# A change to a kernel

A Trainium2 kernel in raw Bass. Each change is traced through the code before it is run; then its result is given, and at the end why.

## The inputs

From the reference program:

~~~python
kernel_name = 'mk_conv_preact_d2_conv_nchw64_r2_66e8d2'
~~~

The reference program's inputs, by name, type and shape:

~~~text
x: float32 [16, 32, 64, 64]
L0_conv_w: float32 [32, 32, 3, 3]
L0_conv_b: float32 [32]
L0_conv_w_child: float32 [32, 32, 3, 3]
L0_conv_b_child: float32 [32]
L0_conv_gate: float32 [1]
L1_conv_dictionary: float32 [512, 256]
~~~

## The kernel

This version passes the check below. Parts that the changes do not touch are left out, as marked.

~~~python
import numpy as np
import concourse.bass as bass
import concourse.mybir as mybir
from contextlib import ExitStack
F32 = mybir.dt.float32
BF16 = mybir.dt.bfloat16
U32 = mybir.dt.uint32
ALU = mybir.AluOpType
ACT = mybir.ActivationFunctionType
AX = mybir.AxisListType
def build_program(nc, x_in, w_in, b_in, wc_in, bc_in, gate_in, dict_in, out):
    IMAGES, C, H, W = x_in.shape
    P = 128
    ATOM_DIM, ATOMS = dict_in.shape
    PATCH = 4
    GR = H // PATCH
    PIX = GR * W
    PAD_W = W + 2
    STEPS = 5
    IMG_R = 4
    ROUNDS = IMAGES // IMG_R
    TILES = 4
    CHUNKS = ATOMS // P
    TAPS = 9
    HALF = PIX // 2
    GN_EPS = 1e-5
    DIAG_EPS = 1e-5
    SCALE_EPS = 1e-5
    NORM_EPS = 1e-10
    JUNK = 6
    ctx = ExitStack()
    with ctx:
        def sb(name, shape, dt=F32):
            return ctx.enter_context(nc.sbuf_tensor(name, shape, dt))
        def sem(name):
            return ctx.enter_context(nc.semaphore(name))
        gram_dram = nc.dram_tensor("gram", [ATOMS, ATOMS], F32, kind="Internal").ap()
        ident = sb("ident", [P, P])
# ... lines 39 to 50 left out
        d_sb = sb("d_sb", [P, PATCH, ATOMS])
        d_t = sb("d_t", [P, CHUNKS, PATCH, P])
        xa = sb("xa", [P, IMG_R, GR + 1, PAD_W])
        sum_x = sb("sum_x", [P, 2, IMG_R])
        sum_1 = sb("sum_1", [P, 3, IMG_R])
        gn = sb("gn", [P, 2, 12, IMG_R])
        xb = sb("xb", [P, 2, GR, PAD_W])
        x1 = sb("x1", [P, IMAGES, PIX])
# ... lines 59 to 86 left out
        picked = sb("picked", [P, 2, 2, STEPS, ATOMS])
        coef_t = sb("coef_t", [P, CHUNKS, 2 * P])
        spare = picked[:, :, :, :, :].rearrange("p a b j n -> p (a b) (j n)")
        w_raw = spare[:, 0, 0:2 * C * TAPS].rearrange("p (i n) -> p i n", i=2)
        w_tmp = spare[:, 1, 0:3 * C * TAPS].rearrange("p (i n) -> p i n", i=3)
        d_tmp = x1[:, IMAGES - 1, :].rearrange("p (c a) -> p c a", a=ATOMS)
        d_norm = x1[:, IMAGES - 2, :].rearrange("p (c a) -> p c a", a=ATOMS)
        w_t = spare[:, 2, 0:TAPS * C].rearrange("p (t c) -> p t c", c=C)
        gram = coef_t[:, :, :]
        unread = z[:, 0:2, :].rearrange("p m n -> p (m n)").bitcast(BF16)[:, 0:3 * (GR + 1) * W].rearrange(
            "p (a g w) -> p a g w", a=3, w=W)
        iota_i = junk[:, 0:2, :].rearrange("p a n -> p (a n)").bitcast(U32)
        h = [ctx.enter_context(nc.psum_tensor(f"h{s}", [P, TILES, ATOMS], F32)) for s in range(2)]
        conv_ps = ctx.enter_context(nc.psum_tensor("conv_ps", [P, 2, HALF], F32))
        back_ps = [ctx.enter_context(nc.psum_tensor(f"back_ps{b}", [P, 2, 2 * P], F32)) for b in range(2)]
# ... lines 102 to 113 left out
        d_root = sem("d_root")
        d_ready = sem("d_ready")
        d_t_ps = sem("d_t_ps")
        d_t_done = sem("d_t_done")
        gram_ps = sem("gram_ps")
        gram_sb_done = sem("gram_sb_done")
        gram_stored = sem("gram_stored")
        xa_loaded = [sem(f"xa_loaded{m}") for m in range(IMG_R)]
        xb_loaded = [sem(f"xb_loaded{m}") for m in range(2)]
        x_stats = sem("x_stats")
        x_stats_ps = sem("x_stats_ps")
        x_var = sem("x_var")
        x_root = sem("x_root")
        x_params = sem("x_params")
        x_normed = sem("x_normed")
        w_mid_ready = sem("w_mid_ready")
        conv_done = sem("conv_done")
        x1_done = sem("x1_done")
        y_stats = sem("y_stats")
        y_stats_ps = sem("y_stats_ps")
        y_var = sem("y_var")
        y_root = sem("y_root")
        y_params = sem("y_params")
        z_done = sem("z_done")
        h_ready = [sem(f"h_ready{s}") for s in range(2)]
        score_ready = [sem(f"score_ready{s}") for s in range(2)]
        idx_ready = [sem(f"idx_ready{s}") for s in range(2)]
        rows_in = [[sem(f"rows_in{s}_{j}") for j in range(STEPS - 1)] for s in range(2)]
        dx_ready = [sem(f"dx_ready{s}") for s in range(2)]
        diag_ready = [sem(f"diag_ready{s}") for s in range(2)]
        h_read = [sem(f"h_read{s}") for s in range(2)]
        picked_ready = sem("picked_ready")
        coef_ready = sem("coef_ready")
        coef_t_ps = sem("coef_t_ps")
        coef_t_done = sem("coef_t_done")
        recon_ps = sem("recon_ps")
        y_done = sem("y_done")
        y_stored = sem("y_stored")
        dve_step = sem("dve_step")
        pool_step = sem("pool_step")
        act_step = sem("act_step")
        block = ctx.enter_context(nc.Block())
        held = {eng: sem(f"held_{name}") for name, eng in (('pool', nc.gpsimd), ('pe', nc.tensor), ('act', nc.scalar), ('dve', nc.vector))}
        def hold(eng, signal, value):
            eng.wait_ge(signal, value)
            eng.sem_inc(held[eng], 1)
        @block.sync
        def _(sp):
            def rows_by_group(image):
                return image.rearrange("c (g q) w -> q c g w", q=PATCH)
            def source(n):
                return x_in[n] if isinstance(n, int) else x_in[bass.ds(n, 1)].rearrange("a c r w -> (a c) r w")
            first = slice(0, 3 * C)
            last = slice(3 * C, 4 * C)
            def load_a(n, m):
                src = source(n)
                sp.dma_start(xa[first, m, 0:GR, 1:W + 1],
                             rows_by_group(src)[0:3]).then_inc(xa_loaded[m], 16)
                sp.dma_start(xa[last, m, 1:GR + 1, 1:W + 1], src[:, PATCH - 1:H:PATCH, :]).then_inc(xa_loaded[m], 16)
            def load_b(n, m):
                src = source(n)
                sp.dma_start(xb[first, m % 2, 0:GR, 1:W + 1],
                             rows_by_group(src)[1:4]).then_inc(xb_loaded[m % 2], 16)
                sp.dma_start(xb[last, m % 2, 0:GR - 1, 1:W + 1], src[:, PATCH:H:PATCH, :]).then_inc(xb_loaded[m % 2], 16)
            def for_all_groups(t):
                return t.rearrange("(a o) n -> a o n", a=1).to_broadcast([PATCH, C, t.shape[1]])
            sp.dma_start(gate[:, 0:1], gate_in.rearrange("(a b) -> a b", a=1).to_broadcast([P, 1])).then_inc(gate_loaded, 16)
            load_a(0, 0)
            for i, (w_d, b_d) in enumerate([(w_in, b_in), (wc_in, bc_in)]):
                sp.dma_start(w_raw[:, i, :],
                             for_all_groups(w_d.rearrange("o i a b -> o (i a b)"))).then_inc(w_loaded, 16)
                sp.dma_start(b_raw[:, i:i + 1],
                             for_all_groups(b_d.rearrange("(o i) -> o i", i=1))).then_inc(w_loaded, 16)
            load_a(1, 1)
            d_view = dict_in.rearrange("(c r x) a -> r c (x a)", r=PATCH, x=PATCH)
            for q in range(PATCH):
                sp.dma_start(d_sb[q * C:(q + 1) * C, :, :].rearrange("p x a -> p (x a)"), d_view[q]).then_inc(d_loaded, 16)
            load_a(2, 2)
            load_a(3, 3)
            load_b(0, 0)
            load_b(1, 1)
            sp.wait_ge(gram_sb_done, 1)
            sp.dma_start(gram_dram.rearrange("(k p) a -> p k a", p=P), gram[:, :, :]).then_inc(gram_stored, 16)
            def loads_ahead(f, more=True):
                for m in range(IMG_R):
                    n = IMG_R * f + m
                    if more or m + 2 < IMG_R:
                        sp.wait_ge(conv_done, 2 * n + 2)
                        load_b(n + 2, m)
                    if more:
                        load_a(n + IMG_R, m)
            def store(r, m):
                n = IMG_R * r + m
                sp.wait_ge(y_done, 2 * n + 4)
                dst = out[n] if isinstance(n, int) else out[bass.ds(n, 1)].rearrange("a c r w -> (a c) r w")
                src = x1[:, n, :] if isinstance(n, int) else x1[:, bass.ds(n, 1), :].rearrange("p a n -> p (a n)")
                sp.dma_start(rows_by_group(dst), src.rearrange("p (g w) -> p g w", w=W)).then_inc(y_stored, 16)
            def body(r, front, more, behind):
                if behind:
                    store(r - 1, 0)
                if front:
                    loads_ahead(r + 1, more)
                if behind:
                    for m in range(1, IMG_R):
                        store(r - 1, m)
            loads_ahead(0)
            body(0, True, True, False)
            with sp.Fori(1, ROUNDS - 2) as r:
                body(r, True, True, True)
            body(ROUNDS - 2, True, False, True)
            body(ROUNDS - 1, False, False, True)
            for m in range(IMG_R):
                store(ROUNDS - 1, m)
            sp.wait_ge(y_stored, 16 * IMAGES)
        @block.gpsimd
        def _(pool):
            n = 0
            def step(ins):
                nonlocal n
                n += 1
                ins.then_inc(pool_step, 1)
                pool.wait_ge(pool_step, n)
            step(nc.gpsimd.memset(ident[:, :], 0.0))
            step(nc.gpsimd.memset(same_channel[:, :], 0.0))
            step(nc.gpsimd.memset(center[:, :], 0.0))
            step(nc.gpsimd.memset(ones[:, :], 1.0))
            step(nc.gpsimd.iota(iota_i[:, :], pattern=[[1, ATOMS]], base=0, channel_multiplier=0))
            def put_ones(t, offset):
                step(nc.gpsimd.affine_select(out=t, in_=t, compare_op=ALU.not_equal, fill=1.0,
                                             base=-offset, pattern=[[1, t.shape[1]]], channel_multiplier=-1))
            put_ones(ident[:, :], 0)
            for q in range(1 - PATCH, PATCH):
                put_ones(same_channel[:, :], q * C)
            put_ones(center[:, 0:P // 2], 0)
            put_ones(center[:, P // 2:P], -C)
            nc.gpsimd.tensor_copy(iota[:, :], iota_i[:, :]).then_inc(const_done, 1)
            def gather(r, s, k):
                hold(pool, idx_ready[s], (STEPS - 1) * r + k + 1)
                for t in range(TILES):
                    pool.indirect_dma_start(out=rows[s][:, k, t, :], out_offset=None, in_=gram_dram[:, :],
                                            in_offset=bass.IndirectOffsetOnAxis(ap=idx_u[s][:, k, t:t + 1], axis=0)
                                            ).then_inc(rows_in[s][k], 16)
            pool.wait_ge(gram_stored, 16)
            pool_base = n
            def sum_picked(r, m):
                for t in range(2):
                    hold(pool, picked_ready, 2 * (IMG_R * r + m) + t + 1)
                    for j in range(1, STEPS):
                        last = nc.gpsimd.tensor_tensor(picked[:, m % 2, t, 0, :], picked[:, m % 2, t, 0, :],
                                                       picked[:, m % 2, t, j, :], ALU.add)
                        if j < STEPS - 1:
                            count = pool_base + 2 * (STEPS - 2) * (IMG_R * r + m) + (STEPS - 2) * t + j
                            last.then_inc(pool_step, 1)
                            hold(pool, pool_step, count)
                    last.then_inc(coef_ready, 1)
            def body(r, behind):
                for k in range(STEPS - 1):
                    for s in range(2):
                        gather(r, s, k)
                        if behind and (s, k) in sums_after:
                            sum_picked(r - 1, sums_after[s, k])
                sum_picked(r, 0)
# ... lines 276 to 281 left out
            sum_picked(ROUNDS - 1, 3)
        @block.tensor
        def _(pe):
            def mm(dst, lhs, rhs, start, stop, skip=False):
                return nc.tensor.matmul(dst, lhs, rhs, start=start, stop=stop, skip_group_check=skip)
            pe.sem_inc(coef_t_ps, 2)
            pe.wait_ge(const_done, 1)
            pe.wait_ge(w_sum_ready, 1)
            mm(conv_ps[:, 0, 0:2], ones[:, :], w_sum[:, :], True, True).then_inc(w_sum_ps, 1)
            pe.wait_ge(d_sq, 1)
            for c in range(PATCH):
                last = mm(conv_ps[:, 1, 0:ATOMS], ones[:, :], d_tmp[:, c, :], c == 0, c == PATCH - 1)
            last.then_inc(d_sq_ps, 1)
            def x_sums(f):
                pe.wait_ge(x_stats, 2 * IMG_R * (f + 1))
                mm(conv_ps[:, 0, 0:2 * IMG_R], same_channel[:, :], sum_x[:, :, :].rearrange("p a m -> p (a m)"),
                   True, True).then_inc(x_stats_ps, 1)
            pe.wait_ge(w_ready, 1)
            x_sums(0)
            pe.wait_ge(d_ready, 1)
            for k in range(CHUNKS):
                for c in range(PATCH):
                    last = nc.tensor.transpose(back_ps[k][:, c // 2, c % 2 * P:(c % 2 + 1) * P],
                                               d_sb[:, c, k * P:(k + 1) * P], ident[:, :])
            last.then_inc(d_t_ps, 1)
            for k in range(CHUNKS):
                for c in range(PATCH):
                    last = mm(h[0][:, 2 * k, :], d_sb[:, c, k * P:(k + 1) * P], d_sb[:, c, :], c == 0, c == PATCH - 1)
            last.then_inc(gram_ps, 1)
            def y_sums(f):
                pe.wait_ge(y_stats, IMG_R * (f + 1))
                mm(conv_ps[:, 0, 0:3 * IMG_R], same_channel[:, :], sum_1[:, :, :].rearrange("p a m -> p (a m)"),
                   True, True).then_inc(y_stats_ps, 1)
            def conv(f, m):
                n = IMG_R * f + m
                hold(pe, x_normed, n + 1)
                hold(pe, w_mid_ready, f + 1)
                for b in range(2):
                    if not (isinstance(f, int) and f == 0 and m == 0):
                        hold(pe, x1_done, 2 * n - 1 + b)
                    for i, kx in enumerate((0, 2, 1)):
                        wk = w_mid[:, m, :] if kx == 1 else w_taps[:, kx, :]
                        rows_ = slice(b * GR // 2, (b + 1) * GR // 2)
                        for half, src in enumerate((xa[:, m], xb[:, m % 2])):
                            part = slice(half * P // 2, (half + 1) * P // 2)
                            last = mm(conv_ps[part, b, :], wk[:, part], src[:, rows_, kx:kx + W], i == 0, i == 2, True)
                    last.then_inc(conv_done, 1)
            def correlate(f, s):
                pe.wait_ge(z_done, IMG_R * f + 2 * s + 2)
                if not (isinstance(f, int) and f == 0):
                    pe.wait_ge(h_read[s], STEPS * f)
                for t in range(TILES):
                    zt = z[:, 2 * s + t // 2, t % 2 * HALF:(t % 2 + 1) * HALF].rearrange("p (n c) -> p c n", c=PATCH)
                    for c in range(PATCH):
                        last = mm(h[s][:, t, :], zt[:, c, :], d_sb[:, c, :], t % 2 == 0 and c == 0, c == PATCH - 1, True)
                    if t % 2:
                        last.then_inc(h_ready[s], 1)
            def update(r, s, k):
                pe.wait_ge(rows_in[s][k], 16 * TILES * (r + 1))
                for t in range(TILES):
                    pe.wait_ge(diag_ready[s], TILES * (r * (STEPS - 1) + k) + t + 1)
                    for j in range(k + 1):
                        last = mm(h[s][:, t, :], diag[s][:, t, j, :], rows[s][:, j, t, :], False, j == k, True)
                    if t % 2:
                        last.then_inc(h_ready[s], 1)
            def coef_transposes(r, m):
                n = IMG_R * r + m
                pe.wait_ge(coef_ready, 2 * n + 2)
                pe.wait_ge(y_done, 2 * n + 2)
                for k in range(CHUNKS):
                    for t in range(2):
                        last = nc.tensor.transpose(back_ps[0][:, k, t * P:(t + 1) * P],
                                                   picked[:, m % 2, t, 0, k * P:(k + 1) * P], ident[:, :])
                last.then_inc(coef_t_ps, 1)
            def reconstruct(r, m):
                n = IMG_R * r + m
                pe.wait_ge(coef_t_done, n + 1)
                for half in (1, 0):
                    for c2 in range(2):
                        c = 2 * half + c2
                        if isinstance(n, int):
                            res = x1[:, n, c:PIX:PATCH]
                        else:
                            res = x1[:, bass.ds(n, 1), c:PIX:PATCH].rearrange("p a n -> p (a n)")
                        mm(back_ps[half][:, c2, :], ident[:, :], res, c2 == 0, False, True)
                        for k in range(CHUNKS):
                            last = mm(back_ps[half][:, c2, :], d_t[:, k, c, :], coef_t[:, k, :], False,
                                      k == CHUNKS - 1, True)
                    last.then_inc(recon_ps, 1)
            for m in range(IMG_R):
                conv(0, m)
            y_sums(0)
            pe.wait_ge(gram_sb_done, 1)
            pe.wait_ge(d_t_done, 1)
            correlate(0, 0)
            def body(r, front, behind):
                f = r + 1
                b = r - 1
                correlate(r, 1)
                if front:
                    x_sums(f)
                if behind:
                    coef_transposes(b, 0)
                    reconstruct(b, 0)
                update(r, 0, 0)
                update(r, 1, 0)
                if front:
                    conv(f, 0)
                update(r, 0, 1)
                if behind:
                    coef_transposes(b, 1)
                if front:
                    conv(f, 1)
                update(r, 1, 1)
                if front:
                    conv(f, 2)
                if behind:
                    reconstruct(b, 1)
                update(r, 0, 2)
                if front:
                    conv(f, 3)
                update(r, 1, 2)
                if front:
                    y_sums(f)
                update(r, 0, 3)
                if behind:
                    coef_transposes(b, 2)
                    reconstruct(b, 2)
                update(r, 1, 3)
                if behind:
                    coef_transposes(b, 3)
                    reconstruct(b, 3)
                if front:
                    correlate(f, 0)
            body(0, True, False)
            with pe.Fori(1, ROUNDS - 1) as r:
                body(r, True, True)
            body(ROUNDS - 1, False, True)
# ... lines 420 to 423 left out
        def _(act):
            act.wait_ge(gate_loaded, 16)
            nc.scalar.activation(gate[:, 1:2], gate[:, 0:1], ACT.Sigmoid).then_inc(gate_done, 1)
            def x_statistics(f, m):
                hold(act, xa_loaded[m], 16 * 2 * (f + 1))
                for i, func in enumerate((ACT.Copy, ACT.Square)):
                    n = 2 * m + i
                    if n >= 3:
                        hold(act, x_stats, 2 * IMG_R * f + n - 2)
                    nc.scalar.activation(unread[:, n % 3], xa[:, m, :, 1:W + 1], func,
                                         accum_out=sum_x[:, i, m:m + 1]).then_inc(x_stats, 1)
            def root(ready, done, which, f):
                act.wait_ge(ready, f + 1)
                nc.scalar.activation(gn[:, which, 5, :], gn[:, which, 4, :], ACT.Sqrt).then_inc(done, 1)
            def norm_x(f, m):
                if m == 0:
                    act.wait_ge(x_params, f + 1)
                act.wait_ge(xb_loaded[m % 2], 16 * 2 * (2 * f + m // 2 + 1))
                bias, scale = gn[:, 0, 9, m:m + 1], gn[:, 0, 8, m:m + 1]
                inner = slice(0, (PATCH - 1) * C)
                for part in (xa[:, m, 1:GR], xa[inner, m, 0:1], xb[:, m % 2, 0:GR - 1], xb[inner, m % 2, GR - 1:GR]):
                    n_part = part.shape[0]
                    last = nc.scalar.activation(part[:, :, 1:W + 1], part[:, :, 1:W + 1], ACT.Identity,
                                                bias=bias[0:n_part], scale=scale[0:n_part])
                last.then_inc(x_normed, 1)
            def image_of(t, n):
                return t[:, n, :] if isinstance(n, int) else t[:, bass.ds(n, 1), :].rearrange("p a n -> p (a n)")
            def out_conv(f, m):
                n = IMG_R * f + m
                hold(act, conv_done, 2 * n + 2)
                for b in range(2):
                    nc.scalar.activation(image_of(x1, n)[:, b * HALF:(b + 1) * HALF], conv_ps[:, b, :], ACT.Identity,
                                         bias=gn[:, 0, 10, m:m + 1], accum_out=sum_1[:, b, m:m + 1]).then_inc(x1_done, 1)
                hold(act, x1_done, 2 * n + 2)
                nc.scalar.activation(z[:, m, :], image_of(x1, n), ACT.Square, accum_out=sum_1[:, 2, m:m + 1]
                                     ).then_inc(y_stats, 1)
            def norm_y(f, m):
                n = IMG_R * f + m
                if m == 0:
                    hold(act, y_params, f + 1)
                nc.scalar.activation(z[:, m, :], image_of(x1, n), ACT.Identity,
                                     bias=gn[:, 1, 9, m:m + 1], scale=gn[:, 1, 8, m:m + 1]).then_inc(z_done, 1)
            def scores(r, s, k):
                for b in range(2):
                    act.wait_ge(h_ready[s], 2 * (STEPS * r + k) + b + 1)
                    if b == 0 and not (isinstance(r, int) and r == 0 and k == 0):
                        act.wait_ge(h_read[s], STEPS * r + k)
                    nc.scalar.activation(score[s][:, 2 * b:2 * b + 2, :], h[s][:, 2 * b:2 * b + 2, :], ACT.Abs
                                         ).then_inc(score_ready[s], 1)
            def diags(r, s, k):
                act.wait_ge(dx_ready[s], (STEPS - 1) * r + k + 1)
                if not (isinstance(r, int) and r == 0 and k == 0):
                    act.wait_ge(h_ready[s], 2 * (STEPS * r + k) + 2)
                for t in range(TILES):
                    for j in range(k + 1):
                        last = nc.scalar.activation(diag[s][:, t, j, :], ident[:, :], ACT.Copy, scale=dx[s][:, t, j:j + 1])
                    last.then_inc(diag_ready[s], 1)
            def copy_coef(r, m):
                n = IMG_R * r + m
                act.wait_ge(coef_t_ps, n + 3)
                nc.scalar.activation(coef_t[:, :, :], back_ps[0][:, :, :], ACT.Copy, scale=-1.0).then_inc(coef_t_done, 1)
            def out_back(r, m):
                n = IMG_R * r + m
                dst = image_of(x1, n).rearrange("p (n c) -> p c n", c=PATCH)
                for q, half in enumerate((1, 0)):
                    hold(act, recon_ps, 2 * n + q + 1)
                    nc.scalar.activation(dst[:, 2 * half:2 * half + 2, :], back_ps[half][:, :, :], ACT.Copy).then_inc(y_done, 1)
            act.sem_inc(y_done, 2)
            act.wait_ge(pads_zero, 1)
            x_statistics(0, 0)
            x_statistics(0, 1)
            act.wait_ge(d_loaded, 16 * PATCH)
            nc.scalar.activation(d_tmp[:, :, :], d_sb[:, :, :], ACT.Square).then_inc(d_sq, 1)
            x_statistics(0, 2)
            x_statistics(0, 3)
            act.wait_ge(d_nrm, 1)
            nc.scalar.activation(d_norm[:, 1, :], d_norm[:, 0, :], ACT.Sqrt).then_inc(d_root, 1)
            root(x_var, x_root, 0, 0)
            act.wait_ge(d_t_ps, 1)
            for k in range(CHUNKS):
                last = nc.scalar.activation(d_t[:, k, :, :].rearrange("p c n -> p (c n)"),
                                            back_ps[k][:, :, :].rearrange("p a n -> p (a n)"), ACT.Copy)
            last.then_inc(d_t_done, 1)
            norm_x(0, 0)
            norm_x(0, 1)
            for m in range(IMG_R):
                out_conv(0, m)
                if m + 2 < IMG_R:
                    norm_x(0, m + 2)
            root(y_var, y_root, 1, 0)
            for m in range(IMG_R):
                norm_y(0, m)
            scores(0, 0, 0)
            def body(r, front, behind):
                f = r + 1
                b = r - 1
                if front:
                    for m in range(IMG_R):
                        x_statistics(f, m)
                scores(r, 1, 0)
                if behind:
                    copy_coef(b, 0)
                if front:
                    root(x_var, x_root, 0, f)
                diags(r, 0, 0)
                if behind:
                    out_back(b, 0)
                if front:
                    norm_x(f, 0)
                scores(r, 0, 1)
                if front:
                    norm_x(f, 1)
                diags(r, 1, 0)
                scores(r, 1, 1)
                diags(r, 0, 1)
                if front:
                    out_conv(f, 0)
                scores(r, 0, 2)
                if behind:
                    copy_coef(b, 1)
                if front:
                    norm_x(f, 2)
                diags(r, 1, 1)
                if front:
                    out_conv(f, 1)
                scores(r, 1, 2)
                if front:
                    norm_x(f, 3)
                diags(r, 0, 2)
                if behind:
                    out_back(b, 1)
                if front:
                    out_conv(f, 2)
                scores(r, 0, 3)
                diags(r, 1, 2)
                if front:
                    out_conv(f, 3)
                scores(r, 1, 3)
                diags(r, 0, 3)
                if front:
                    root(y_var, y_root, 1, f)
                scores(r, 0, 4)
                if behind:
                    copy_coef(b, 2)
                diags(r, 1, 3)
                if front:
                    norm_y(f, 0)
                    norm_y(f, 1)
                if behind:
                    out_back(b, 2)
# ... lines 574 to 576 left out
                if front:
                    norm_y(f, 2)
                    norm_y(f, 3)
                if behind:
                    out_back(b, 3)
# ... lines 582 to 591 left out
        def _(dve):
            v = nc.vector
            n = 0
            def step(ins):
                nonlocal n
                n += 1
                ins.then_inc(dve_step, 1)
                return n
            def after(count):
                dve.wait_ge(dve_step, count)
            def sync():
                after(n)
            def restart():
                nonlocal n
                sync()
                dve.sem_clear(dve_step)
                n = 0
# ... lines 609 to 629 left out
            def together(*parts):
                parts = list(parts)
                while parts:
                    for part in list(parts):
                        if next(part, parts) is parts:
                            parts.remove(part)
                        else:
                            yield
            def run(*parts):
                for _ in together(*parts):
                    pass
            def variance(f, which, sums, done):
                g = gn[:, which]
                dve.wait_ge(sums, f + 1)
                first = 1 - which
                c = step(v.tensor_scalar(g[:, first:3, :].rearrange("p a m -> p (a m)"),
                                         conv_ps[:, 0, 0:(3 - first) * IMG_R], 1.0 / (H * W), None, ALU.mult))
                yield
                if which:
                    after(c)
                    c = step(v.tensor_tensor(g[:, 1, :], g[:, 0, :], g[:, 1, :], ALU.add))
                    yield
                after(c)
                c = step(v.tensor_tensor(g[:, 3, :], g[:, 1, :], g[:, 1, :], ALU.mult))
                yield
                after(c)
                c = step(v.tensor_tensor(g[:, 3, :], g[:, 2, :], g[:, 3, :], ALU.subtract))
                yield
                after(c)
                v.tensor_scalar(g[:, 4, :], g[:, 3, :], 0.0, GN_EPS, ALU.max, ALU.add).then_inc(done, 1)
            def norm_params(f, which, root_done, done):
                g = gn[:, which]
                dve.wait_ge(root_done, f + 1)
                c = step(v.reciprocal(g[:, 6, :], g[:, 5, :]))
                yield
                after(c)
                c = step(v.tensor_tensor(g[:, 6, :], g[:, 6, :], g[:, 4, :], ALU.mult))
                yield
                after(c)
                c = step(v.tensor_tensor(g[:, 7, :], g[:, 5, :], g[:, 6, :], ALU.add))
                yield
                after(c)
                c = step(v.tensor_scalar(g[:, 7, :], g[:, 7, :], 0.5, None, ALU.mult))
                yield
                after(c)
                c = step(v.reciprocal(g[:, 8, :], g[:, 7, :]))
                c2 = step(v.tensor_scalar(g[:, 10, :], g[:, 1, :], b_eff[:, 0:1], None, ALU.add))
                yield
                after(c)
                c = step(v.scalar_tensor_tensor(out=g[:, 9, :], in0=g[:, 1, :], scalar=-1.0, in1=g[:, 8, :],
                                                op0=ALU.mult, op1=ALU.mult))
                yield
                after(c)
                dve.sem_inc(done, 1)
                if which == 0:
                    for m in range(IMG_R):
                        c = step(v.scalar_tensor_tensor(out=w_mid[:, m, :], in0=center[:, :], scalar=gn[:, 0, 7, m:m + 1],
                                                        in1=w_taps[:, 1, :], op0=ALU.mult, op1=ALU.add))
                        yield
                    after(c)
                    dve.sem_inc(w_mid_ready, 1)
# ... lines 691 to 743 left out
            def pick(s, t, k, source, dst):
                if junk_n[0] >= JUNK:
                    after(junk_c[junk_n[0] % JUNK])
                junk_c[junk_n[0] % JUNK] = step(v.scalar_tensor_tensor(
                    out=junk[:, junk_n[0] % JUNK, :], in0=iota[:, :], scalar=idx[s][:, t, k:k + 1],
                    in1=source, op0=ALU.is_equal, op1=ALU.mult, accum_out=dst))
                junk_n[0] += 1
            junk_c = [0] * JUNK
            def extract(r, s, k, other=iter(())):
                for j in range(k):
                    if j == k - 1:
                        dve.wait_ge(rows_in[s][j], 16 * TILES * (r + 1))
                    for t in range(TILES):
                        pick(s, t, k, rows[s][:, j, t, :], g_at[s][:, t, j:j + 1])
                        next(other, None)
                for t in range(TILES):
                    pick(s, t, k, h[s][:, t, :], h_at[s][:, t:t + 1])
                    next(other, None)
                for _ in other:
                    pass
            def solve(r, s, k):
                T = TILES
                sync()
                dve.sem_inc(h_read[s], 1)
                if k > 0:
# ... lines 769 to 780 left out
                    c2 = step(v.tensor_tensor(prod[s][:, :, 0:k, 0:k],
                                              n_inv[s][:, :, 0:k, 0:k].rearrange("p t i j -> p t j i"), a_b, ALU.mult))
                    yield
                    after(c)
                    c = step(v.tensor_reduce(d_neg[s][:, :], aw[s][:, :, 0:k], AX.X, ALU.add, negate=True))
                    after(c2)
                    c2 = step(v.tensor_reduce(n_inv[s][:, :, k, 0:k], prod[s][:, :, 0:k, 0:k], AX.X, ALU.add, negate=True))
                    yield
                    after(c)
                    c = step(v.tensor_scalar(d_k[s][:, :], d_neg[s][:, :], 1.0, DIAG_EPS, ALU.add, ALU.max))
                    yield
                    after(c)
# ... lines 793 to 795 left out
                c = step(v.scalar_tensor_tensor(out=c_neg[s][:, :], in0=h_at[s][:, :], scalar=-1.0, in1=rd[s][:, :, k],
                                                op0=ALU.mult, op1=ALU.mult))
                yield
                after(c)
                c_b = c_neg[s][:, :].rearrange("p (t a) -> p t a", a=1).to_broadcast([P, T, k + 1])
                c = step(v.tensor_tensor(dx[s][:, :, 0:k + 1], n_inv[s][:, :, k, 0:k + 1], c_b, ALU.mult))
                yield
                after(c)
                if k < STEPS - 1:
                    dve.sem_inc(dx_ready[s], 1)
                if k == 0:
                    step(v.tensor_copy(x_neg[s][:, :, 0], dx[s][:, :, 0]))
                else:
                    total = x_neg[s] if k < STEPS - 1 else x_last[s]
                    step(v.tensor_tensor(total[:, :, 0:k + 1], x_neg[s][:, :, 0:k + 1], dx[s][:, :, 0:k + 1], ALU.add))
            def scatter(r, m):
                hold(dve, coef_t_ps, IMG_R * r + m + 1)
                for t in range(2):
                    tile = 2 * (m % 2) + t
                    for j in range(STEPS):
                        c = step(v.tensor_scalar(picked[:, m % 2, t, j, :], iota[:, :], idx_last[m // 2][:, tile, j:j + 1],
                                                 x_last[m // 2][:, tile, j:j + 1], ALU.is_equal, ALU.mult))
                        yield
                    after(c)
                    dve.sem_inc(picked_ready, 1)
            dve.wait_ge(w_loaded, 16 * 4)
            step(v.tensor_reduce(w_sum[:, :], w_raw[:, :, :], AX.X, ALU.add, apply_absolute_value=True))
            sync()
            dve.sem_inc(w_sum_ready, 1)
            dve.wait_ge(w_sum_ps, 1)
            step(v.tensor_scalar(w_scale[:, 0:2], conv_ps[:, 0, 0:2], 1.0 / (PATCH * C * C * TAPS), SCALE_EPS, ALU.mult, ALU.max))
            sync()
            step(v.tensor_scalar(w_scale[:, 2:4], w_scale[:, 0:2], 0.5, None, ALU.mult))
            dve.wait_ge(gate_done, 1)
            sync()
            for i in range(2):
                step(v.tensor_scalar(w_tmp[:, 0, :], w_raw[:, i, :], w_scale[:, 2 + i:3 + i], w_scale[:, i:i + 1], ALU.is_gt, ALU.mult))
                step(v.tensor_scalar(w_tmp[:, 1, :], w_raw[:, i, :], -1.0, w_scale[:, 2 + i:3 + i], ALU.mult, ALU.is_gt))
                sync()
                step(v.tensor_scalar(w_tmp[:, 1, :], w_tmp[:, 1, :], w_scale[:, i:i + 1], None, ALU.mult))
                sync()
                step(v.tensor_tensor(w_raw[:, i, :], w_tmp[:, 0, :], w_tmp[:, 1, :], ALU.subtract))
                sync()
            step(v.scalar_tensor_tensor(out=w_tmp[:, 2, :], in0=w_raw[:, 1, :], scalar=gate[:, 1:2], in1=w_raw[:, 0, :],
                                        op0=ALU.mult, op1=ALU.add))
            step(v.scalar_tensor_tensor(out=b_eff[:, :], in0=b_raw[:, 1:2], scalar=gate[:, 1:2], in1=b_raw[:, 0:1],
                                        op0=ALU.mult, op1=ALU.add))
            sync()
            for tap in range(TAPS):
                step(v.transpose(w_t[:, tap, :], w_tmp[:, 2, :].rearrange("p (i t) -> p t i", t=TAPS)[:, tap, :]))
            sync()
            for p in range(PATCH):
                held_rows = (0, 1, 2, -1) if p < 2 else (1, 2, 3, 4)
                for q in range(PATCH):
                    ky = held_rows[q] - p + 1
                    if 0 <= ky < 3:
                        part = slice(q * C, (q + 1) * C)
                        step(v.tensor_copy(w_taps[part, :, p * C:(p + 1) * C], w_t[part, 3 * ky:3 * ky + 3, :]))
            sync()
            dve.sem_inc(w_ready, 1)
            dve.wait_ge(const_done, 1)
            run(variance(0, 0, x_stats_ps, x_var))
            dve.wait_ge(d_sq_ps, 1)
            step(v.tensor_copy(d_norm[:, 0, :], conv_ps[:, 1, 0:ATOMS]))
            sync()
            dve.sem_inc(d_nrm, 1)
            run(norm_params(0, 0, x_root, x_params))
            dve.wait_ge(d_root, 1)
            step(v.reciprocal(d_norm[:, 2, :], d_norm[:, 1, :]))
            sync()
            step(v.tensor_tensor(d_norm[:, 3, :], d_norm[:, 2, :], d_norm[:, 0, :], ALU.mult))
            sync()
            step(v.tensor_tensor(d_norm[:, 2, :], d_norm[:, 3, :], d_norm[:, 1, :], ALU.add))
            sync()
            step(v.tensor_scalar(d_norm[:, 3, :], d_norm[:, 2, :], 0.5, NORM_EPS, ALU.mult, ALU.add))
            sync()
            step(v.reciprocal(d_norm[:, 2, :], d_norm[:, 3, :]))
            sync()
            for c in range(PATCH):
                step(v.tensor_tensor(d_sb[:, c, :], d_sb[:, c, :], d_norm[:, 2, :], ALU.mult))
            sync()
            dve.sem_inc(d_ready, 1)
            dve.wait_ge(gram_ps, 1)
            for k in range(CHUNKS):
                step(v.tensor_copy(gram[:, k, :], h[0][:, 2 * k, :]))
            sync()
            for k in range(CHUNKS):
                step(v.scalar_tensor_tensor(out=gram[:, k, k * P:(k + 1) * P], in0=ident[:, :], scalar=DIAG_EPS,
                                            in1=gram[:, k, k * P:(k + 1) * P], op0=ALU.mult, op1=ALU.add))
            sync()
            dve.sem_inc(gram_sb_done, 1)
            run(variance(0, 1, y_stats_ps, y_var))
            run(norm_params(0, 1, y_root, y_params))
            def body(r, front, behind):
                f = r + 1
                restart()
                junk_n[0] = 0
                nothing = iter(())
                for k in range(STEPS):
                    rows_of = scatter(r - 1, k + 1) if behind and k in (1, 2) else nothing
                    beside = [nothing] * 4
                    if front and k == 0:
                        beside[1] = variance(f, 0, x_stats_ps, x_var)
                        beside[2] = norm_params(f, 0, x_root, x_params)
                    if front and k == 3:
                        beside[3] = variance(f, 1, y_stats_ps, y_var)
                    if front and k == 4:
                        beside[0] = norm_params(f, 1, y_root, y_params)
                    scan(r, 0, k, together(solve(r, 1, k - 1), beside[0]) if k else nothing)
                    select(r, 0, k, rows_of)
                    extract(r, 0, k, beside[1])
                    scan(r, 1, k, together(solve(r, 0, k), beside[2]))
                    if k == STEPS - 1:
                        rows_of = scatter(r, 0)
                    select(r, 1, k, rows_of)
                    if not front and k == STEPS - 1:
                        run(rows_of)
                        run(scatter(r, 1))
                    if k < STEPS - 1:
                        run(rows_of)
                    extract(r, 1, k, beside[3])
                run(solve(r, 1, STEPS - 1), rows_of)
                if front:
                    run(scatter(r, 1))
            body(0, True, False)
            with dve.Fori(1, ROUNDS - 1) as r:
                body(r, True, True)
            body(ROUNDS - 1, False, True)
            sync()
            for m in range(2, IMG_R):
                run(scatter(ROUNDS - 1, m))
_INS = ['x', 'L0_conv_w', 'L0_conv_b', 'L0_conv_w_child', 'L0_conv_b_child', 'L0_conv_gate', 'L1_conv_dictionary']
def kernel(**inputs):
# ... lines 929 to 934 left out
    for name in _INS:
        a = _np.ascontiguousarray(inputs[name])
        arrays[f"in_{name}"] = a
        args.append(nc.dram_tensor(f"in_{name}", a.shape, _mybir.dt.from_np(a.dtype), kind="ExternalInput").ap())
    result = nc.dram_tensor("out_0", inputs['x'].shape, _mybir.dt.float32, kind="ExternalOutput").ap()
    build_program(nc, *args, result)
    r = _run(nc, [arrays], core_ids=[0])
    return r.results[0]["out_0"]
~~~

## The check

Each version is built for the chip and then run in the instruction-level simulator with its race detector on. The run must end, and the outputs must be finite and agree with the reference within bounds. A version can fail by a data race, a semaphore race, a deadlock, NaN or inf, wrong values, a read of memory that it has not written, or a refusal by the build. The simulator fills memory that was never written with NaN and refuses most reads of bytes that still belong to an earlier tile. The race detector takes semaphore waits and drains, with what follows from them, as order. Queue order serves between TensorE's matmuls and transposes, except in the row-tile case below; on another engine it does not order a compute instruction's write after an earlier compute instruction's read, whatever the distance. It also counts as data races, when nothing orders them, two engines on one PSUM bank and 32-partition quadrant, reads included; two matmuls from different row tiles of one tiling mode into one bank and quadrant; and two Pool instructions in which different Q7 cores both read or both write the same 16 partitions, the cores being counted from each operand's start partition. A wait on an engine's compute instruction covers its earlier compute instructions. Most reads of SBUF or PSUM bytes last written under another tensor's name are refused, padding included.

## Change 1, to the kernel above

~~~diff
--- before.py
+++ after.py
@@ -154,6 +154,10 @@
         act_step = sem("act_step")
         block = ctx.enter_context(nc.Block())
         held = {eng: sem(f"held_{name}") for name, eng in (('pool', nc.gpsimd), ('pe', nc.tensor), ('act', nc.scalar), ('dve', nc.vector))}
+        def image_parts(m):
+            inner = slice(0, (PATCH - 1) * C)
+            return [part[:, :, 1:W + 1] for part in (xa[:, m, 1:GR], xb[:, m % 2, 0:GR - 1],
+                                                     xa[inner, m, 0:1], xb[inner, m % 2, GR - 1:GR])]
         def hold(eng, signal, value):
             eng.wait_ge(signal, value)
             eng.sem_inc(held[eng], 1)
@@ -298,16 +302,18 @@
                    True, True).then_inc(x_stats_ps, 1)
             pe.wait_ge(w_ready, 1)
             x_sums(0)
-            pe.wait_ge(d_ready, 1)
-            for k in range(CHUNKS):
-                for c in range(PATCH):
-                    last = nc.tensor.transpose(back_ps[k][:, c // 2, c % 2 * P:(c % 2 + 1) * P],
-                                               d_sb[:, c, k * P:(k + 1) * P], ident[:, :])
-            last.then_inc(d_t_ps, 1)
-            for k in range(CHUNKS):
-                for c in range(PATCH):
-                    last = mm(h[0][:, 2 * k, :], d_sb[:, c, k * P:(k + 1) * P], d_sb[:, c, :], c == 0, c == PATCH - 1)
-            last.then_inc(gram_ps, 1)
+            def transpose_atoms():
+                pe.wait_ge(d_ready, 1)
+                for k in range(CHUNKS):
+                    for c in range(PATCH):
+                        last = nc.tensor.transpose(back_ps[k][:, c // 2, c % 2 * P:(c % 2 + 1) * P],
+                                                   d_sb[:, c, k * P:(k + 1) * P], ident[:, :])
+                last.then_inc(d_t_ps, 1)
+            def gram_matrix():
+                for k in range(CHUNKS):
+                    for c in range(PATCH):
+                        last = mm(h[1][:, 2 * k, :], d_sb[:, c, k * P:(k + 1) * P], d_sb[:, c, :], c == 0, c == PATCH - 1)
+                last.then_inc(gram_ps, 1)
             def y_sums(f):
                 pe.wait_ge(y_stats, IMG_R * (f + 1))
                 mm(conv_ps[:, 0, 0:3 * IMG_R], same_channel[:, :], sum_1[:, :, :].rearrange("p a m -> p (a m)"),
@@ -370,10 +376,12 @@
                     last.then_inc(recon_ps, 1)
             for m in range(IMG_R):
                 conv(0, m)
+            transpose_atoms()
             y_sums(0)
+            gram_matrix()
+            correlate(0, 0)
             pe.wait_ge(gram_sb_done, 1)
             pe.wait_ge(d_t_done, 1)
-            correlate(0, 0)
             def body(r, front, behind):
                 f = r + 1
                 b = r - 1
@@ -440,11 +448,9 @@
                     act.wait_ge(x_params, f + 1)
                 act.wait_ge(xb_loaded[m % 2], 16 * 2 * (2 * f + m // 2 + 1))
                 bias, scale = gn[:, 0, 9, m:m + 1], gn[:, 0, 8, m:m + 1]
-                inner = slice(0, (PATCH - 1) * C)
-                for part in (xa[:, m, 1:GR], xa[inner, m, 0:1], xb[:, m % 2, 0:GR - 1], xb[inner, m % 2, GR - 1:GR]):
+                for part in image_parts(m):
                     n_part = part.shape[0]
-                    last = nc.scalar.activation(part[:, :, 1:W + 1], part[:, :, 1:W + 1], ACT.Identity,
-                                                bias=bias[0:n_part], scale=scale[0:n_part])
+                    last = nc.scalar.activation(part, part, ACT.Identity, bias=bias[0:n_part], scale=scale[0:n_part])
                 last.then_inc(x_normed, 1)
             def image_of(t, n):
                 return t[:, n, :] if isinstance(n, int) else t[:, bass.ds(n, 1), :].rearrange("p a n -> p (a n)")
@@ -499,20 +505,14 @@
             act.wait_ge(d_nrm, 1)
             nc.scalar.activation(d_norm[:, 1, :], d_norm[:, 0, :], ACT.Sqrt).then_inc(d_root, 1)
             root(x_var, x_root, 0, 0)
+            for m in range(IMG_R):
+                out_conv(0, m)
+            root(y_var, y_root, 1, 0)
             act.wait_ge(d_t_ps, 1)
             for k in range(CHUNKS):
                 last = nc.scalar.activation(d_t[:, k, :, :].rearrange("p c n -> p (c n)"),
                                             back_ps[k][:, :, :].rearrange("p a n -> p (a n)"), ACT.Copy)
             last.then_inc(d_t_done, 1)
-            norm_x(0, 0)
-            norm_x(0, 1)
-            for m in range(IMG_R):
-                out_conv(0, m)
-                if m + 2 < IMG_R:
-                    norm_x(0, m + 2)
-            root(y_var, y_root, 1, 0)
-            for m in range(IMG_R):
-                norm_y(0, m)
             scores(0, 0, 0)
             def body(r, front, behind):
                 f = r + 1
@@ -854,12 +854,22 @@
             sync()
             dve.sem_inc(w_ready, 1)
             dve.wait_ge(const_done, 1)
-            run(variance(0, 0, x_stats_ps, x_var))
             dve.wait_ge(d_sq_ps, 1)
             step(v.tensor_copy(d_norm[:, 0, :], conv_ps[:, 1, 0:ATOMS]))
             sync()
             dve.sem_inc(d_nrm, 1)
+            run(variance(0, 0, x_stats_ps, x_var))
             run(norm_params(0, 0, x_root, x_params))
+            def apply_norm_x(m):
+                dve.wait_ge(xb_loaded[m % 2], 16 * 2 * (m // 2 + 1))
+                for part in image_parts(m):
+                    n_part = part.shape[0]
+                    c = step(v.tensor_scalar(part, part, gn[0:n_part, 0, 8, m:m + 1], gn[0:n_part, 0, 9, m:m + 1],
+                                             ALU.mult, ALU.add))
+                after(c)
+                dve.sem_inc(x_normed, 1)
+            apply_norm_x(0)
+            apply_norm_x(1)
             dve.wait_ge(d_root, 1)
             step(v.reciprocal(d_norm[:, 2, :], d_norm[:, 1, :]))
             sync()
@@ -875,17 +885,24 @@
                 step(v.tensor_tensor(d_sb[:, c, :], d_sb[:, c, :], d_norm[:, 2, :], ALU.mult))
             sync()
             dve.sem_inc(d_ready, 1)
+            apply_norm_x(2)
+            apply_norm_x(3)
+            run(variance(0, 1, y_stats_ps, y_var))
+            run(norm_params(0, 1, y_root, y_params))
+            for m in range(IMG_R):
+                c = step(v.tensor_scalar(z[:, m, :], x1[:, m, :], gn[:, 1, 8, m:m + 1], gn[:, 1, 9, m:m + 1],
+                                         ALU.mult, ALU.add))
+                after(c)
+                dve.sem_inc(z_done, 1)
             dve.wait_ge(gram_ps, 1)
             for k in range(CHUNKS):
-                step(v.tensor_copy(gram[:, k, :], h[0][:, 2 * k, :]))
+                step(v.tensor_copy(gram[:, k, :], h[1][:, 2 * k, :]))
             sync()
             for k in range(CHUNKS):
                 step(v.scalar_tensor_tensor(out=gram[:, k, k * P:(k + 1) * P], in0=ident[:, :], scalar=DIAG_EPS,
                                             in1=gram[:, k, k * P:(k + 1) * P], op0=ALU.mult, op1=ALU.add))
             sync()
             dve.sem_inc(gram_sb_done, 1)
-            run(variance(0, 1, y_stats_ps, y_var))
-            run(norm_params(0, 1, y_root, y_params))
             def body(r, front, behind):
                 f = r + 1
                 restart()
~~~

### Trace

**Step 1. Hunks in order.**
1. New `image_parts(m)`: four views of `xa[:, m]` and `xb[:, m % 2]`.
2. PE: the atom transposes (`back_ps`, `d_t_ps`) and the Gram matmuls become functions. The Gram target moves from `h[0]` to `h[1]`.
3. PE: the transposes now follow the four `conv(0, m)`. The order is then `y_sums(0)`, `gram_matrix()`, `correlate(0, 0)`, then the waits on `gram_sb_done` and `d_t_done`.
4. ACT `norm_x`: uses `image_parts`, so two parts change order.
5. ACT prologue: `norm_x(0, ...)` and `norm_y(0, ...)` leave. The `out_conv(0, m)` and the y root come before the `d_t` copy.
6. DVE: the `d_norm[:, 0]` copy precedes `variance(0, 0)`. `apply_norm_x(0)` and `(1)` are added, incrementing `x_normed`.
7. DVE: `apply_norm_x(2)` and `(3)`, the y variance and parameters, and the `z` normalisation (`z_done`) now come before the wait on `gram_ps`, the Gram copy and `gram_sb_done`.

**Step 2. Are the image views legal and disjoint?** `P` is 128 and there are four groups of `C`, so `C` is 32 and `inner` is partitions 0 to 95. Rows 1..GR-1 of `xa` and row 0 on `inner` are disjoint, and the two `xb` views likewise. Each DVE instruction has one tensor input in SBUF and two fp32 `[P, 1]` scalars, all starting at partition 0. Input and output coincide exactly, so the partial-overlap hazard of the two-port mode is not present. The formula is x times row 8 plus row 9, the scale and bias that ACT used. These operands are sound.

**Step 3. Does moving the d_sq copy before the variance block anything?** PE runs the `w_sum` matmul, waits `d_sq` 1, signals `d_sq_ps`, then waits `w_ready` and runs `x_sums(0)`. DVE increments `w_ready` before it waits on `d_sq_ps`. ACT increments `d_sq` after `x_statistics(0, 1)`, needing only `d_loaded`, whose loads SP issues early. DVE then signals `d_nrm` and waits `x_stats_ps`. ACT needs `d_nrm` before its Sqrt and then `x_var`, which DVE supplies. The chain moves forward.

**Step 4. Is the first in-place write on DVE ordered after earlier users of xa and xb?** ACT waits `xa_loaded[m]` before its statistics reads. PE's `x_sums(0)` waits `x_stats` at 8, and DVE waits `x_stats_ps` in `variance`. That covers both the DMA writes and the ACT reads for all four images. For `xb`, `apply_norm_x(0)` waits `xb_loaded[0]` at 32, and `apply_norm_x(1)` waits `xb_loaded[1]` at 32. SP issues `load_b(0, 0)` and `load_b(1, 1)`, two increments of 16 each, before any wait. Both calls complete and `x_normed` reaches 2.

**Step 5. PSUM bank order for the first convolutions.** `conv(0, 0)` writes both banks of `conv_ps`. DVE's reads of bank 1 (the d_sq copy) and bank 0 (the variance) precede its `x_normed` increment, through `sync()` and `after(c)`. PE holds `x_normed` 1, so no conflict arises. ACT's `out_conv(0, 0)` reads `gn[:, 0, 10]` without its former `x_params` wait, but it holds `conv_done` 2, which follows `x_normed` 1, which follows the DVE write of that row. This closes by transitivity.

**Step 6. Trips m = 0, 1 of the convolution.** `conv(0, 0)` raises `conv_done` to 2 and ACT raises `x1_done` to 2. `conv(0, 1)` holds `x_normed` 2 and `x1_done` 1 and 2, then raises `conv_done` to 4. ACT's `out_conv(0, 1)` follows. `conv(0, 2)` holds `x_normed` 3.

**Step 7. Who supplies x_normed 3?** DVE goes on: `d_root` is available, the dictionary is normalised, and `d_ready` is incremented. Then `apply_norm_x(2)` executes `dve.wait_ge(xb_loaded[m % 2], 16 * 2 * (m // 2 + 1))`, which is `xb_loaded[0]` at 64. The first load left it at 32. The next 32 come from `load_b(2, 0)`.

Where is that issued? The SP queue after the two early loads reads:
`sp.wait_ge(gram_sb_done, 1)`, the store of `gram`, and then, after function definitions, `loads_ahead(0)`. With m = 0 that last call waits `conv_done` at 2 and calls `load_b(2, 0)`. Although `conv_done` already stands at 4, SP is still held at `gram_sb_done`.

Who increments `gram_sb_done`? Only `dve.sem_inc(gram_sb_done, 1)`, which in the new order stands after `apply_norm_x(2)`, `apply_norm_x(3)`, the y parameters, the `z` loop and `gram_ps`. DVE waits for SP's load, and SP waits for DVE's later increment. The cycle is closed.

**Step 8. Could something break the cycle?** `load_b` is the only printed code incrementing `xb_loaded`, and the sync block is printed whole. The diff does not touch SP. In the earlier version ACT performed `norm_x(0, 2)` while DVE reached `gram_sb_done` without needing the second `xb` loads, so the same SP wait was harmless there. PE adds a second dependence: `gram_matrix()` now follows all `conv(0, m)` and `y_sums(0)`, and `conv(0, 2)` is stuck on `x_normed` 3. So `gram_ps` could not arrive either.

**Step 9. Remaining places, briefly.** `h[1]` takes the Gram product. `correlate(0, 1)` is after PE's `gram_sb_done` wait, so its overwrite is ordered after DVE's copy. `x_normed` and `z_done` change incrementing engine after round 0, but ACT's later increments follow `x_params` or `y_params` at 2, which DVE raises after its own. `d_t_ps` is waited for by ACT only after `out_conv(0, 3)` and the y root, and it is never reached. The omitted parts of `scan`, `select` and `solve` run only in the round bodies, after the stall.

**Step 10. Forecast.** The only fault found is the cycle of step 7, and it holds on every schedule because each wait is on a fixed in-order instruction stream. The accesses before the stall are ordered by steps 4 and 5, so no race is expected ahead of it. The run should stop with DVE at `xb_loaded[0]` 64, SP at `gram_sb_done` 1, PE at `x_normed` 3 and ACT at `conv_done` 6: a deadlock.

Verdict before the run: it deadlocks (chance of passing: 2 in 100).

### Result

The version deadlocked.

~~~text
DeadlockException: Deadlock detected!
simulate(): machine quiescent with 9 timeline(s) still parked — deadlock:
  Core 0: SP waits for DVE, DVE waits for SP.
  The program has branches, so an instruction said to be still to come may never run.
  Core 0: SP is stuck at I-74 (DMACopy, kernel.py:200): gram_sb_done (Sem117) is 0 and must be >= 1. DVE I-3193 (EventSemaphore, just before kernel.py:607) would add 1, but comes 35 instructions after I-3136, where DVE is stuck.
  Core 0: DVE is stuck at I-3136 (TensorScalarPtr, kernel.py:867): xb_loaded0 (Sem123) is 32 and must be >= 64. SP I-76 (DMACopy, kernel.py:179) would add 16, but comes 1 instruction after I-74, where SP is stuck; 13 more instructions would add to it.
  Core 0: PE is stuck at I-809 (EventSemaphore, just before kernel.py:290): x_normed (Sem130) is 2 and must be >= 3. DVE I-3141 (EventSemaphore, just before kernel.py:867) would add 1, but comes 4 instructions after I-3136, where DVE is stuck; 9 more instructions would add to it.
  Core 0: ACT is stuck at I-2005 (EventSemaphore, just before kernel.py:461): conv_done (Sem132) is 4 and must be >= 6. PE I-819 (Matmult, kernel.py:290) would add 1, but comes 8 instructions after I-809, where PE is stuck; 19 more instructions would add to it.
  Core 0: PL is stuck at I-236 (EventSemaphore, just before kernel.py:257): gram_stored (Sem118
~~~

## Trying a fix

Step 7 found it: SP at `gram_sb_done` (0, needs 1) precedes the load that DVE awaits at `xb_loaded0` (32, needs 64). SP must issue both remaining round-0 `xb` loads before waiting for the Gram matrix; moving its store after `loads_ahead(0)` keeps the change's DVE and PE order.

~~~diff
--- before.py
+++ after.py
@@ -197,6 +197,4 @@
             load_b(0, 0)
             load_b(1, 1)
-            sp.wait_ge(gram_sb_done, 1)
-            sp.dma_start(gram_dram.rearrange("(k p) a -> p k a", p=P), gram[:, :, :]).then_inc(gram_stored, 16)
             def loads_ahead(f, more=True):
                 for m in range(IMG_R):
@@ -222,4 +220,6 @@
                         store(r - 1, m)
             loads_ahead(0)
+            sp.wait_ge(gram_sb_done, 1)
+            sp.dma_start(gram_dram.rearrange("(k p) a -> p k a", p=P), gram[:, :, :]).then_inc(gram_stored, 16)
             body(0, True, True, False)
             with sp.Fori(1, ROUNDS - 2) as r:
~~~

`loads_ahead(0)` needs `conv_done` only up to 8, and none of the four first convolutions needs the Gram matrix. The store still precedes `body(0, True, True, False)`, whose convolutions need Pool's gathers. Each early load follows the convolution that last read its buffer, and the semaphore totals stay unchanged. The remaining risk is a race after the old stall, for instance around `z`, though `z_done` and `h_ready` appear to order it. A pass is likely. Chance of passing: 88 in 100.

The patched version passed the check.

The run confirms that the cycle is gone and that no second fault shows in the check; the patched version was not run on a chip. The patch cures the fault and undoes no part of the change. Behind `loads_ahead(0)` the store follows `conv_done` at 8, which it did already: `gram_matrix()` follows all four first convolutions on PE, and `gram_sb_done` follows `gram_ps`. Another place, untried, is Pool's queue, which waits on `gram_stored` anyway.

## Why change 1 failed

The rule comes from the code and the message: a queue cannot pass an unmet wait, so an increment behind it comes only once that wait is met. Before the change, the Gram matmuls stood ahead of the convolutions on PE, and DVE waited for no `xb` load ahead of `gram_sb_done`, so SP's wait could end without the later loads. A chip would likely hang too (not run): the Trainium skill's page on debugging hangs lists an unsatisfiable set of semaphore waits as a cause.

The trace in hindsight. The trace's forecast was right. Step 7 decided it, and the values in step 10 match the message.

Step 3 is false in "needing only `d_loaded`". On ACT's queue the `d_sq` activation also stands behind `gate_loaded`, `pads_zero` and, through `x_statistics(0, 0)` and `(0, 1)`, `xa_loaded[0]` and `xa_loaded[1]` at 32. This does not alter the finding, since the run got past that point.

Step 8's second dependence, the Gram matmuls behind the convolutions, remains in the patched version and is harmless once the loads go first. Step 9's remark on the round bodies leans on lines left out.

To carry over. When a wait is moved ahead of an increment on one queue, check whether the queue that would meet the wait, by a load or any other increment, first waits on that increment, directly or through other queues; count the semaphore value reached before that point.
